# A change to a kernel

A Trainium2 kernel in Tile for eight cores. Each change is traced through the code before it is run; then its result is given, and at the end why.

## The inputs

From the reference program:

~~~python
kernel_name = 'mk_conv_seq_d1_conv_nchw512_372756'
_drawn_inputs = setup_float32
def setup_float32(seed: int = 0):
    np.random.seed(seed)
    _w = jnp.asarray
    def _rec_inputs():
        import jax
        import jax.numpy as jnp
        _gk = jax.random.key(0)
        x = 7.22e-05 + 1 * jax.random.normal(jax.random.fold_in(_gk, 1), (16, 512, 32, 32), jnp.float32)
        return x
    x = _rec_inputs()
    def _L0_conv_setup():
        import jax, jax.numpy as jnp
        import numpy as np
        NUM_GROUPS = 32
        EPS = 1e-06
        NUM_HEADS = 8
        def group_norm32(x, gamma, beta):
            b, c, h, w = x.shape
            xf = x.astype(jnp.float32).reshape(b, NUM_GROUPS, -1)
            mean = xf.mean(axis=-1, keepdims=True)
            var = xf.var(axis=-1, keepdims=True)
            xn = ((xf - mean) * jax.lax.rsqrt(var + EPS)).reshape(b, c, h, w)
            xn = xn * gamma[None, :, None, None] + beta[None, :, None, None]
            return xn.astype(x.dtype)
        key = jax.random.key(0)
        ks = jax.random.split(key, 4)
        b, c, h, w = (16, 512, 32, 32)
        x = jax.random.normal(ks[0], (b, c, h, w), dtype=jnp.float32)
        w_qkv = jax.random.normal(ks[1], (3 * c, c), dtype=jnp.float32) * (1.0 / np.sqrt(c))
        b_qkv = jnp.zeros((3 * c,), dtype=jnp.float32)
        w_proj = jax.random.normal(ks[2], (c, c), dtype=jnp.float32) * (1.0 / np.sqrt(c))
        b_proj = jnp.zeros((c,), dtype=jnp.float32)
        gamma = jnp.ones((c,), dtype=jnp.float32)
        beta = jnp.zeros((c,), dtype=jnp.float32)
        return {'x': x, 'w_qkv': w_qkv, 'b_qkv': b_qkv, 'w_proj': w_proj, 'b_proj': b_proj, 'gamma': gamma, 'beta': beta}
    _L0_conv_all = _L0_conv_setup()
    _L0_conv_in = {k: v for k, v in _L0_conv_all.items() if k in ('w_qkv', 'b_qkv', 'w_proj', 'b_proj', 'gamma', 'beta', )}
    del _L0_conv_all
    return {
        "x": x,
        "L0_conv_w_qkv": _L0_conv_in["w_qkv"],
        "L0_conv_b_qkv": _L0_conv_in["b_qkv"],
        "L0_conv_w_proj": _L0_conv_in["w_proj"],
        "L0_conv_b_proj": _L0_conv_in["b_proj"],
        "L0_conv_gamma": _L0_conv_in["gamma"],
        "L0_conv_beta": _L0_conv_in["beta"],
    }
def setup_float32(seed=0):
    import zlib
    import numpy as np
    out = dict(_drawn_inputs(seed))
    spreads = {'L0_conv_b_qkv': (0.0, 0.1),
     'L0_conv_b_proj': (0.0, 0.1),
     'L0_conv_gamma': (1.0, 0.2),
     'L0_conv_beta': (0.0, 0.1)}
    factors = {}
    for name, (base, spread) in spreads.items():
        noise = np.random.default_rng([zlib.crc32(name.encode()), seed]).standard_normal(out[name].shape)
        drawn = base * np.exp(spread * noise) if base else spread * noise
        out[name] = jnp.asarray(drawn.astype(out[name].dtype))
    for name, factor in factors.items():
        out[name] = (out[name] * factor).astype(out[name].dtype)
    return out
def setup_inputs():
    return {k: jnp.asarray(v).astype(jnp.bfloat16) for k, v in setup_float32(0).items()}
~~~

## The kernel

This version passes the check below.

~~~python
import concourse.bass as bass
import concourse.tile as tile
from concourse import mybir
from concourse.masks import make_identity
from concourse.libnrt import PhysicalAddress
from concourse.kernels.custom_comms.operand import get_peer_info
BF = mybir.dt.bfloat16
F32 = mybir.dt.float32
ACT = mybir.ActivationFunctionType
OP = mybir.AluOpType
ET = mybir.EngineType
L2P = {PhysicalAddress.from_phys(p).to_logical(): PhysicalAddress.from_phys(p) for p in range(128)}
NB = 2
NT = 4
HW = 1024
SCALE = 0.125
EPS = 1e-6
SLICES = {0: [(0, 512), (512, 512)], 1: [(0, 512), (512, 256), (768, 256)]}
def input_shard_spec():
    return {"x": (("core_a", "core_b", "hbm"), None, None, None)}
class Step:
    __slots__ = ("b", "si", "n0", "ns", "pair", "ms", "unit")
class Unit:
    __slots__ = ("b", "si", "n0", "ns", "pair", "steps", "idx", "ptiles")
def build_units():
    units = []
    for b in range(NB):
        combos = []
        for si, (n0, ns) in enumerate(SLICES[b]):
            for pair in range(4):
                combos.append((si, n0, ns, pair))
        for si, n0, ns, pair in combos:
            u = Unit()
            u.b, u.si, u.n0, u.ns, u.pair, u.idx = b, si, n0, ns, pair, len(units)
            u.steps = []
            u.ptiles = {}
            units.append(u)
    steps = []
    for u in units:
        per = 512 // u.ns
        for m0 in range(0, 8, per):
            s = Step()
            s.b, s.si, s.n0, s.ns, s.pair, s.unit = u.b, u.si, u.n0, u.ns, u.pair, u
            s.ms = list(range(m0, m0 + per))
            u.steps.append(len(steps))
            steps.append(s)
    return units, steps
def kernel(tc, ins, outs):
    nc = tc.nc
    out = outs[0]
    x, wqkv, bqkv = ins["x"], ins["L0_conv_w_qkv"], ins["L0_conv_b_qkv"]
    wproj, bproj = ins["L0_conv_w_proj"], ins["L0_conv_b_proj"]
    gamma, beta = ins["L0_conv_gamma"], ins["L0_conv_beta"]
    units, steps = build_units()
    pieces = [(b, si, n0, ns) for b in range(NB) for si, (n0, ns) in enumerate(SLICES[b])]
    land = {}
    for b, si, n0, ns in pieces:
        land[b, si] = nc.dram_tensor(f"land_{b}_{si}", [8, 128, NT * ns], BF)
    from contextlib import ExitStack
    with ExitStack() as st:
        def pool(name, bufs=1, **kw):
            return st.enter_context(tc.tile_pool(name=name, bufs=bufs, **kw))
        const = pool("const")
        psS = pool("psS", 2, space=bass.MemoryType.PSUM)
        psM = pool("psM", 4, space=bass.MemoryType.PSUM)
        ppool = pool("ppool", 34)
        work = pool("work", 2)
        opool = pool("opool", 3)
        xs = [const.tile([128, NT, HW], BF, name=f"x{b}") for b in range(NB)]
        xn = [const.tile([128, NT, HW], BF, name=f"xn{b}") for b in range(NB)]
        wT = const.tile([128, NT, 1536], BF, name="wT")
        wpT = const.tile([128, NT, 512], BF, name="wpT")
        qk = [[const.tile([128, 2, HW], BF, name=f"qk{b}_{p}") for p in range(4)] for b in range(NB)]
        vv = [[const.tile([128, 8, 65], BF, name=f"v{b}_{m}") for m in range(8)] for b in range(NB)]
        ident = const.tile([128, 128], BF, name="ident")
        gmat = const.tile([128, 128], F32, name="gmat")
        par = const.tile([24, 128], BF, name="par")
        parT = const.tile([128, 24], F32, name="parT")
        bvb = const.tile([128, 512], BF, name="bvb")
        rzall = const.tile([128, 128], F32, name="rzall")
        def xsrc(b, t):
            return x[b, t * 128:(t + 1) * 128].rearrange("p h w -> p (h w)")
        for t in range(NT):
            nc.sync.dma_start(out=xs[0][:, t], in_=xsrc(0, t))
        nc.gpsimd.dma_start(out=par[0:4], in_=gamma.rearrange("(t p) -> t p", p=128))
        nc.gpsimd.dma_start(out=par[4:8], in_=beta.rearrange("(t p) -> t p", p=128))
        nc.gpsimd.dma_start(out=par[8:12], in_=bproj.rearrange("(t p) -> t p", p=128))
        nc.gpsimd.dma_start(out=par[12:24], in_=bqkv.rearrange("(t p) -> t p", p=128))
        for k in range(NT):
            nc.sync.dma_start(out=wT[:, k, 0:1024], in_=wqkv[0:1024, k * 128:(k + 1) * 128], transpose=True)
        for k in range(NT):
            nc.sync.dma_start(out=wT[:, k, 1024:1536], in_=wqkv[1024:1536, k * 128:(k + 1) * 128], transpose=True)
        for k in range(NT):
            nc.sync.dma_start(out=wpT[:, k, :], in_=wproj[:, k * 128:(k + 1) * 128], transpose=True)
        nc.sync.dma_start(out=bvb[:], in_=bqkv[1024:1536].rearrange("(a n) -> a n", a=1).to_broadcast([128, 512]))
        nc.sync.dma_start(out=xs[1][:], in_=x[1].rearrange("(t p) h w -> p t (h w)", p=128))
        st.enter_context(tc.manual_schedule(engines={ET.PE, ET.DVE, ET.Activation, ET.Pool}))
        make_identity(nc, ident[:])
        nc.gpsimd.memset(gmat[:], 1.0 / 16)
        nc.gpsimd.affine_select(out=gmat[:].rearrange("p (g j) -> p g j", j=16), in_=gmat[:].rearrange("p (g j) -> p g j", j=16),
                                pattern=[[-16, 8], [0, 16]], compare_op=OP.is_ge, fill=0.0, base=0, channel_multiplier=1)
        nc.gpsimd.affine_select(out=gmat[:].rearrange("p (g j) -> p g j", j=16), in_=gmat[:].rearrange("p (g j) -> p g j", j=16),
                                pattern=[[16, 8], [0, 16]], compare_op=OP.is_ge, fill=0.0, base=15, channel_multiplier=-1)
        for b in range(NB):
            for m in range(8):
                nc.gpsimd.memset(vv[b][m][:, :, 64:65], 1.0)
        def mm_tile(shape, dtype, name):
            return psM.tile(shape, dtype, name=name, tag="mm")
        wm = const.tile([128, 512], BF, name="wm")
        nc.vector.memset(wm[:], 0.0)
        epst = const.tile([128, 1], F32, name="epst")
        nc.vector.memset(epst[:], EPS)
        sq = const.tile([128, 1], F32, name="sq")
        nc.scalar.activation(sq[:], epst[:], ACT.Sqrt)
        def warm(n):
            wps = mm_tile([128, 512], F32, "wps")
            for i in range(n):
                nc.tensor.matmul(wps[:], wm[:, 0:128], wm[:], start=True, stop=True)
        warm(24)
        ptp = mm_tile([128, 24], BF, "ptp")
        nc.tensor.transpose(ptp[:], par[:], ident[0:24, 0:24])
        gT, bT, bpT, bqT = parT[:, 0:4], parT[:, 4:8], parT[:, 8:12], parT[:, 12:24]
        st2s = [const.tile([128, NT + 1, 2], F32, name=f"st2_{b}") for b in range(NB)]
        abt = [const.tile([128, 2, NT], F32, name=f"ab{b}") for b in range(NB)]
        def stat_tiles(b, halves):
            bss = {}
            for t, hs in halves:
                bss[t] = work.tile([128, 2, 6], F32, name=f"bs{t}")
                for h in hs:
                    nc.vector.bn_stats(bss[t][:, h], xs[b][:, t, h * 512:(h + 1) * 512])
            for t, hs in halves:
                nc.vector.bn_aggr(st2s[b][:, t], bss[t][:, 0:len(hs)].rearrange("p a f -> p (a f)"))
            for t, hs in halves:
                mt = st2s[b][:, t, 0:1]
                nc.vector.scalar_tensor_tensor(st2s[b][:, t, 1:2], mt, mt, st2s[b][:, t, 1:2], op0=OP.mult, op1=OP.add)
                if len(hs) == 1:
                    nc.vector.tensor_scalar(st2s[b][:, t], st2s[b][:, t], 0.5, None, op0=OP.mult)
        def stat_act(b, t, col, lo):
            junk = work.tile([128, HW], BF, name="junk")
            src = xs[b][:, t, lo:HW]
            nc.scalar.activation(junk[:, lo:HW], src, ACT.Identity, scale=1.0 / HW, accum_out=st2s[b][:, col, 0:1])
            nc.scalar.activation(junk[:, lo:HW], src, ACT.Square, scale=1.0 / 32, accum_out=st2s[b][:, col, 1:2])
        def stat_fin(b):
            st2 = st2s[b]
            gp = mm_tile([128, NT, 2], F32, "gp")
            nc.tensor.matmul(gp[:].rearrange("p t k -> p (t k)"), gmat[:], st2[:, 0:NT].rearrange("p t k -> p (t k)"), start=True, stop=(b == 1))
            if b == 0:
                nc.tensor.matmul(gp[:, NT - 1], gmat[:], st2[:, NT], start=False, stop=True)
            gs = work.tile([128, NT, 2], F32, name="gs")
            nc.vector.tensor_copy(gs[:], gp[:])
            var = work.tile([128, NT], F32, name="var")
            nc.vector.tensor_tensor(var[:], gs[:, :, 0], gs[:, :, 0], op=OP.mult)
            nc.vector.tensor_tensor(var[:], gs[:, :, 1], var[:], op=OP.subtract)
            rstd = work.tile([128, NT], F32, name="rstd")
            if b == 0:
                nc.vector.tensor_scalar(var[:], var[:], 0.0, None, op0=OP.max)
                nc.scalar.activation(rstd[:], var[:], ACT.Sqrt, bias=epst[:])
                nc.vector.reciprocal(rstd[:], rstd[:])
            else:
                nc.vector.tensor_scalar(var[:], var[:], 0.0, EPS, op0=OP.max, op1=OP.add)
                ri = rstd[:].bitcast(mybir.dt.int32)
                nc.vector.tensor_scalar(ri, var[:].bitcast(mybir.dt.int32), 1, None, op0=OP.logical_shift_right)
                nc.vector.tensor_scalar(ri, ri, -1, 0x5F3759DF, op0=OP.mult, op1=OP.add)
                tmp = work.tile([128, NT], F32, name="tmp")
                for _ in range(3):
                    nc.gpsimd.tensor_tensor(tmp[:], rstd[:], rstd[:], op=OP.mult)
                    nc.gpsimd.tensor_tensor(tmp[:], tmp[:], var[:], op=OP.mult)
                    nc.gpsimd.tensor_scalar(tmp[:], tmp[:], -0.5, 1.5, op0=OP.mult, op1=OP.add)
                    nc.gpsimd.tensor_tensor(rstd[:], rstd[:], tmp[:], op=OP.mult)
            a, bb = abt[b][:, 0], abt[b][:, 1]
            eng = nc.vector if b == 0 else nc.gpsimd
            eng.tensor_tensor(a, rstd[:], gT, op=OP.mult)
            eng.tensor_tensor(bb, gs[:, :, 0], a, op=OP.mult)
            eng.tensor_tensor(bb, bT, bb, op=OP.subtract)
        def xnorm(b, t):
            a, bb = abt[b][:, 0], abt[b][:, 1]
            if b == 0 and t == 1:
                nc.scalar.activation(xn[b][:, t], xs[b][:, t], ACT.Identity, bias=bb[:, t:t + 1], scale=a[:, t:t + 1])
            elif b == 0:
                nc.vector.tensor_scalar(xn[b][:, t], xs[b][:, t], a[:, t:t + 1], bb[:, t:t + 1], op0=OP.mult, op1=OP.add)
            else:
                nc.gpsimd.tensor_scalar(xn[b][:, t], xs[b][:, t], a[:, t:t + 1], bb[:, t:t + 1], op0=OP.mult, op1=OP.add)
        stat_act(0, 1, 1, 0)
        stat_act(0, 3, 4, 512)
        stat_tiles(0, [(0, (0, 1)), (2, (0, 1)), (3, (0,))])
        nc.vector.tensor_copy(parT[:], ptp[:])
        stat_fin(0)
        warm(9)
        for t in (0, 2, 3, 1):
            xnorm(0, t)
        KORD = (0, 2, 3, 1)
        def f_qk(b, pair, which, half):
            def go():
                ps = mm_tile([128, 512], F32, "qkps")
                ot = which * 4 + pair
                for k in KORD:
                    nc.tensor.matmul(ps[:], wT[:, k, ot * 128:(ot + 1) * 128], xn[b][:, k, half * 512:(half + 1) * 512],
                                     start=(k == KORD[0]), stop=(k == KORD[-1]))
                nc.vector.tensor_scalar(qk[b][pair][:, which, half * 512:(half + 1) * 512], ps[:], bqT[:, ot:ot + 1], None, op0=OP.add)
            return go
        def f_v(b, m):
            def go():
                ps = mm_tile([128, 512], F32, "vps")
                for k in range(NT):
                    nc.tensor.matmul(ps[:], xn[b][:, k, m * 128:(m + 1) * 128], wT[:, k, 1024:1536],
                                     start=(k == 0), stop=(k == NT - 1))
                nc.vector.tensor_tensor(vv[b][m][:, :, 0:64], ps[:].rearrange("p (h d) -> p h d", d=64),
                                        bvb[:].rearrange("p (h d) -> p h d", d=64), op=OP.add)
            return go
        o_tiles = {}
        oT_tiles = {}
        avs = {}
        zoff = [0]
        def f_av(u, e, j):
            nt = u.ns // 128
            def go():
                if j == 0:
                    avs[u.idx, e] = mm_tile([128, 512], F32, "av")
                av = avs[u.idx, e]
                for m in range(8):
                    pt, off = u.ptiles[m]
                    nc.tensor.matmul(av[:, j * 65:(j + 1) * 65], pt[:, e, off + j * 128: off + (j + 1) * 128],
                                     vv[u.b][m][:, u.pair * 2 + e, :], start=(m == 0), stop=(m == 7))
                if j == nt - 1:
                    z0 = zoff[0]
                    zoff[0] += nt
                    if e == 0:
                        o_tiles[u.idx] = opool.tile([128, nt, 128], BF, name="o", tag="o")
                    rz = rzall[:, z0:z0 + nt].rearrange("p (n a) -> p n a", a=1)
                    avv = av[:, 0:nt * 65].rearrange("p (n d) -> p n d", d=65)
                    nc.vector.reciprocal(rz, avv[:, :, 64:65])
                    nc.vector.tensor_tensor(o_tiles[u.idx][:, :, e * 64:(e + 1) * 64], avv[:, :, 0:64],
                                            rz.to_broadcast([128, nt, 64]), op=OP.mult)
            return go
        def f_tr(u):
            nt = u.ns // 128
            def go():
                key = (u.b, u.si)
                if key not in oT_tiles:
                    oT_tiles[key] = opool.tile([128, 4, u.ns], BF, name=f"oT{u.ns}", tag="oT")
                tp = mm_tile([128, u.ns], BF, "trps")
                for j in range(nt):
                    nc.tensor.transpose(tp[:, j * 128:(j + 1) * 128], o_tiles[u.idx][:, j], ident[:])
                nc.vector.tensor_copy(oT_tiles[key][:, u.pair], tp[:])
            return go
        y_tiles = {}
        def f_proj(b, si, n0, ns, ct):
            def go():
                key = (b, si)
                if ct == 0:
                    y_tiles[key] = opool.tile([128, NT, ns], BF, name=f"y{ns}", tag="y")
                ps = mm_tile([128, ns], F32, "pjps")
                for k in range(NT):
                    nc.tensor.matmul(ps[:], wpT[:, k, ct * 128:(ct + 1) * 128], oT_tiles[key][:, k], start=(k == 0), stop=(k == NT - 1))
                nc.vector.scalar_tensor_tensor(y_tiles[key][:, ct], ps[:], bpT[:, ct:ct + 1], xs[b][:, ct, n0:n0 + ns], op0=OP.add, op1=OP.add)
                if ct == NT - 1:
                    send(b, si, n0, ns)
            return go
        piece_no = {(b, si): i for i, (b, si, _, _) in enumerate(pieces)}
        cc = st.enter_context(tc.collective(replica_groups=[list(range(8))], shared_outs=[l[:] for l in land.values()], sems=len(pieces)))
        first = [True]
        def send(b, si, n0, ns):
            recv = cc.sems[piece_no[b, si]]
            y = y_tiles[b, si]
            ld = land[b, si]
            for arm in tc.SwitchCoreId(engines=[ET.Pool, ET.SP], n=128):
                r = arm.logical % 8
                base = arm.logical - r
                if r != 0:
                    pi = get_peer_info(arm.pa, L2P[base])
                    cc.remote_dma(ld[r], y[:].rearrange("p t n -> p (t n)"), remote_sem=recv, pid=pi.peer_pid,
                                  routing_id=pi.peer_routing_id, dma_engine_mask=pi.peer_dma_mask)
                else:
                    if first[0]:
                        cc.wait_entry_barrier(synchronizes=[])
                    tot = sum(bin(get_peer_info(L2P[base + q], arm.pa).peer_dma_mask).count("1") for q in range(1, 8))
                    nc.sync.dma_start(out=out[b].rearrange("(t p) h w -> p t (h w)", p=128)[:, :, n0:n0 + ns], in_=y[:])
                    cc.wait_inc(recv, tot, acquire=[ld[:]])
                    for q in range(1, 8):
                        nc.sync.dma_start(out=out[q * 2 + b].rearrange("(t p) h w -> p t (h w)", p=128)[:, :, n0:n0 + ns],
                                          in_=ld[q].rearrange("p (t n) -> p t n", t=NT))
            first[0] = False
        MM = 0.263
        fill = []
        avq = []
        other = {}
        nsteps = len(steps)
        first_unit = {}
        for u in units:
            first_unit.setdefault((u.b, u.pair), u.steps[0])
        bstart = {0: 0, 1: min(u.steps[0] for u in units if u.b == 1)}
        vdone = [0, 0]
        def add(rel, dl, cost, fn, vb=None):
            fill.append([rel, dl, len(fill), cost, fn, vb])
        B1REL = 30
        half1 = {}
        for u in units:
            if u.n0 >= 512:
                half1.setdefault((u.b, u.pair), u.steps[0])
        for b in range(NB):
            for pair in range(4):
                st0 = first_unit[b, pair]
                for half in range(2):
                    for which in (1, 0):
                        if b == 0 and pair == 0 and half == 0:
                            continue
                        dl = half1[b, pair] - 3 if (half == 1 and which == 0) else st0 + 4 * half - 3
                        add(0 if b == 0 else B1REL, dl, 4 * MM, f_qk(b, pair, which, half))
            for m in range(8):
                add(0 if b == 0 else B1REL, bstart[b] + 10 + m, 4 * MM, f_v(b, m), b)
        lastu = {}
        for u in units:
            lastu[u.b, u.si] = u
            end = u.steps[-1] + 1
            nt = u.ns // 128
            n = len(u.steps)
            for e in range(2):
                for j in range(nt):
                    i = len(avq)
                    avq.append((end, i + (n + 2 if i >= 64 else max(16, min(24, 24 - (i - 16) * 8 // 24))), u, f_av(u, e, j), e == 1 and j == nt - 1))
        for t in range(NT):
            other.setdefault(12 + 3 * t, []).append(lambda t=t: stat_tiles(1, [(t, (0, 1))]))
        other.setdefault(24, []).append(lambda: stat_fin(1))
        for t in range(NT):
            other.setdefault(25, []).append(lambda t=t: xnorm(1, t))
        S = {}
        def emit_qk(s):
            stp = steps[s]
            t = psS.tile([128, 2, 512], F32, name="s", tag="s")
            S[s] = t
            for i, m in enumerate(stp.ms):
                for e in range(2):
                    q = qk[stp.b][stp.pair]
                    nc.tensor.matmul(t[:, e, i * stp.ns:(i + 1) * stp.ns], q[64 * e:64 * e + 64, 1, m * 128:(m + 1) * 128],
                                     q[64 * e:64 * e + 64, 0, stp.n0:stp.n0 + stp.ns], start=True, stop=True)
        def emit_exp(s):
            stp = steps[s]
            p = ppool.tile([128, 2, 512], BF, name="p", tag="p")
            nc.scalar.activation(p[:], S[s][:], ACT.Exp, scale=SCALE)
            for i, m in enumerate(stp.ms):
                stp.unit.ptiles[m] = (p, i * stp.ns)
        PAV, PQK, SW = 0.27, 0.27, 0.22
        future = {}
        for u in units:
            e = max(a[1] for a in avq if a[2] is u)
            future["tr", u.idx] = (e + 2, u.ns // 128 * 0.066)
            if lastu[u.b, u.si] is u:
                for ct in range(4):
                    future["pj", u.b, u.si, ct] = (e + 4 + ct * u.ns // 512, 4 * MM * u.ns / 512)
        def rate(s):
            items = [(a[1], PAV) for a in avq] + [(f[1], f[3]) for f in fill] + list(future.values())
            items.sort()
            best, w = 0.0, 0.0
            for d, c in items:
                w += c
                best = max(best, w / max(1, (min(d, nsteps) - s) // 2 + 1))
            return best
        later = []
        def emit_av(s):
            _, _, u, fn, last = avq.pop(0)
            later.append((1, fn))
            if last:
                d, c = future.pop(("tr", u.idx))
                add(s + 1, s + 2, c, f_tr(u))
                if lastu[u.b, u.si] is u:
                    for ct in range(4):
                        d, c = future.pop(("pj", u.b, u.si, ct))
                        add(s + 3, s + 4 + ct * u.ns // 512, c, f_proj(u.b, u.si, u.n0, u.ns, ct))
        for which in (1, 0):
            f_qk(0, 0, which, 0)()
        emit_qk(0)
        emit_qk(1)
        budget = 0.0
        for s in range(1, nsteps, 2):
            emit_exp(s - 1)
            emit_exp(s)
            budget = min(budget, 0.6) + rate(s)
            for q in (s - 1, s):
                for fn in other.pop(q, []):
                    fn()
            while True:
                cand = [f for f in fill if f[0] <= s]
                f = min(cand, key=lambda f: (f[1], f[2])) if cand else None
                a = avq[0] if avq and avq[0][0] <= s - 1 and vdone[avq[0][2].b] == 8 else None
                if f is not None and (f[1] <= s or (budget >= f[3] * 0.6 and not (a and a[1] <= f[1]))):
                    fill.remove(f)
                    if f[5] is not None:
                        vdone[f[5]] += 1
                    later.append((2 if f[3] < 0.4 else 0, f[4]))
                    budget -= f[3]
                elif a is not None and (a[1] <= s or budget >= PAV / 2):
                    emit_av(s)
                    budget -= PAV
                else:
                    break
            for _, fn in sorted(later, key=lambda it: it[0]):
                fn()
            later.clear()
            for q in (s + 1, s + 2):
                if q < nsteps:
                    emit_qk(q)
        while avq:
            emit_av(nsteps)
        for _, fn in later:
            fn()
        for f in sorted(fill, key=lambda f: (f[1], f[2])):
            f[4]()
~~~

## The check

Each version is built for the chip and then run in the instruction-level simulator with its race detector on. The run must end, and the outputs must be finite and agree with the reference within bounds. A version can fail by a data race, a semaphore race, a deadlock, NaN or inf, wrong values, a read of memory that it has not written, or a refusal by the build. The simulator fills memory that was never written with NaN and refuses most reads of bytes that still belong to an earlier tile. Tile gives a tile its slot at its first write; tiles of one tag take their slots in the order in which the code first writes them, while other ready work may be reordered; a deadlock over slots is found when the kernel is built. The race detector takes semaphore waits and drains, with what follows from them, as order. Queue order serves between TensorE's matmuls and transposes, except in the row-tile case below; on another engine it does not order a compute instruction's write after an earlier compute instruction's read, whatever the distance. It also counts as data races, when nothing orders them, two engines on one PSUM bank and 32-partition quadrant, reads included; two matmuls from different row tiles of one tiling mode into one bank and quadrant; and two Pool instructions in which different Q7 cores both read or both write the same 16 partitions, the cores being counted from each operand's start partition. A wait on an engine's compute instruction covers its earlier compute instructions. Most reads of SBUF or PSUM bytes last written under another tensor's name are refused, padding included.

## Change 1, to the kernel above

~~~diff
--- before.py
+++ after.py
@@ -198,39 +198,96 @@
                                      start=(k == KORD[0]), stop=(k == KORD[-1]))
                 nc.vector.tensor_scalar(qk[b][pair][:, which, half * 512:(half + 1) * 512], ps[:], bqT[:, ot:ot + 1], None, op0=OP.add)
             return go
-        def f_v(b, m):
-            def go():
-                ps = mm_tile([128, 512], F32, "vps")
-                for k in range(NT):
-                    nc.tensor.matmul(ps[:], xn[b][:, k, m * 128:(m + 1) * 128], wT[:, k, 1024:1536],
-                                     start=(k == 0), stop=(k == NT - 1))
+        sync = mybir.DependencyInfo(mybir.DependencyClass.Sync, mybir.DependencyReason.DATA)
+        fscr = const.tile([1, 1], F32, name="fscr")
+        def fence(mms):
+            f = nc.vector.memset(fscr[:], 0.0)
+            for m in mms:
+                tc.add_manual_dep(f.ins, m.ins.name, sync, reason="row tiles share a bank")
+            return f
+        def after(mm, f):
+            tc.add_manual_dep(mm.ins, f.ins.name, sync, reason="row tiles share a bank")
+        def f_pair(items, name):
+            state = {}
+            def go(ph):
+                if ph == 0:
+                    state["ps"] = [mm_tile([128, 512], F32, name) for _ in range(2)]
+                ps = state["ps"]
+                last = [None, None]
+                for ki in range(NT):
+                    for e in range(2):
+                        r = 64 * (e ^ ph)
+                        k, lhsT, rhs, ncol = items[e][0](ki)
+                        mm = nc.tensor.matmul(ps[e][:, 0:ncol], lhsT[r:r + 64], rhs[r:r + 64], start=(ph == 0 and ki == 0), stop=(ph == 1 and ki == NT - 1))
+                        last[e] = mm
+                        if ph == 1 and ki == 0:
+                            after(mm, state["fence"])
+                if ph == 0:
+                    state["fence"] = fence(last)
+                else:
+                    for e in range(2):
+                        items[e][1](ps[e])
+            return go
+        def i_qk(b, pair, which, half):
+            ot = which * 4 + pair
+            def mm(ki):
+                k = KORD[ki]
+                return k, wT[:, k, ot * 128:(ot + 1) * 128], xn[b][:, k, half * 512:(half + 1) * 512], 512
+            def ev(ps):
+                nc.vector.tensor_scalar(qk[b][pair][:, which, half * 512:(half + 1) * 512], ps[:], bqT[:, ot:ot + 1], None, op0=OP.add)
+            return mm, ev
+        def i_v(b, m):
+            def mm(k):
+                return k, xn[b][:, k, m * 128:(m + 1) * 128], wT[:, k, 1024:1536], 512
+            def ev(ps):
                 nc.vector.tensor_tensor(vv[b][m][:, :, 0:64], ps[:].rearrange("p (h d) -> p h d", d=64),
                                         bvb[:].rearrange("p (h d) -> p h d", d=64), op=OP.add)
-            return go
+            return mm, ev
         o_tiles = {}
         oT_tiles = {}
+        y_tiles = {}
+        zoff = [0]
+        def i_proj(b, si, n0, ns, ct):
+            key = (b, si)
+            def mm(k):
+                return k, wpT[:, k, ct * 128:(ct + 1) * 128], oT_tiles[key][:, k], ns
+            def ev(ps):
+                if ct == 0:
+                    y_tiles[key] = opool.tile([128, NT, ns], BF, name=f"y{ns}", tag="y")
+                nc.vector.scalar_tensor_tensor(y_tiles[key][:, ct], ps[:, 0:ns], bpT[:, ct:ct + 1], xs[b][:, ct, n0:n0 + ns], op0=OP.add, op1=OP.add)
+                if ct == NT - 1:
+                    send(b, si, n0, ns)
+            return mm, ev
         avs = {}
-        zoff = [0]
-        def f_av(u, e, j):
+        def f_av(u, ph, j):
             nt = u.ns // 128
             def go():
-                if j == 0:
-                    avs[u.idx, e] = mm_tile([128, 512], F32, "av")
-                av = avs[u.idx, e]
+                if ph == 0 and j == 0:
+                    avs[u.idx] = {"ps": [mm_tile([128, 512], F32, "av") for _ in range(2)]}
+                av = avs[u.idx]["ps"]
+                last = [None, None]
                 for m in range(8):
                     pt, off = u.ptiles[m]
-                    nc.tensor.matmul(av[:, j * 65:(j + 1) * 65], pt[:, e, off + j * 128: off + (j + 1) * 128],
-                                     vv[u.b][m][:, u.pair * 2 + e, :], start=(m == 0), stop=(m == 7))
-                if j == nt - 1:
+                    for e in range(2):
+                        r = 64 * (e ^ ph)
+                        mm = nc.tensor.matmul(av[e][:, j * 65:(j + 1) * 65], pt[r:r + 64, e, off + j * 128: off + (j + 1) * 128],
+                                              vv[u.b][m][r:r + 64, u.pair * 2 + e, :], start=(ph == 0 and m == 0 and j == 0),
+                                              stop=(ph == 1 and m == 7 and j == nt - 1))
+                        last[e] = mm
+                        if ph == 1 and m == 0 and j == 0:
+                            after(mm, avs[u.idx]["fence"])
+                if ph == 0 and j == nt - 1:
+                    avs[u.idx]["fence"] = fence(last)
+                if ph == 1 and j == nt - 1:
                     z0 = zoff[0]
-                    zoff[0] += nt
-                    if e == 0:
-                        o_tiles[u.idx] = opool.tile([128, nt, 128], BF, name="o", tag="o")
-                    rz = rzall[:, z0:z0 + nt].rearrange("p (n a) -> p n a", a=1)
-                    avv = av[:, 0:nt * 65].rearrange("p (n d) -> p n d", d=65)
-                    nc.vector.reciprocal(rz, avv[:, :, 64:65])
-                    nc.vector.tensor_tensor(o_tiles[u.idx][:, :, e * 64:(e + 1) * 64], avv[:, :, 0:64],
-                                            rz.to_broadcast([128, nt, 64]), op=OP.mult)
+                    zoff[0] += 2 * nt
+                    o_tiles[u.idx] = opool.tile([128, nt, 128], BF, name="o", tag="o")
+                    for e in range(2):
+                        rz = rzall[:, z0 + e * nt:z0 + (e + 1) * nt].rearrange("p (n a) -> p n a", a=1)
+                        avv = av[e][:, 0:nt * 65].rearrange("p (n d) -> p n d", d=65)
+                        nc.vector.reciprocal(rz, avv[:, :, 64:65])
+                        nc.vector.tensor_tensor(o_tiles[u.idx][:, :, e * 64:(e + 1) * 64], avv[:, :, 0:64],
+                                                rz.to_broadcast([128, nt, 64]), op=OP.mult)
             return go
         def f_tr(u):
             nt = u.ns // 128
@@ -238,23 +295,14 @@
                 key = (u.b, u.si)
                 if key not in oT_tiles:
                     oT_tiles[key] = opool.tile([128, 4, u.ns], BF, name=f"oT{u.ns}", tag="oT")
-                tp = mm_tile([128, u.ns], BF, "trps")
+                tp = [mm_tile([128, nt, 64], BF, "trps") for _ in range(2)]
                 for j in range(nt):
-                    nc.tensor.transpose(tp[:, j * 128:(j + 1) * 128], o_tiles[u.idx][:, j], ident[:])
-                nc.vector.tensor_copy(oT_tiles[key][:, u.pair], tp[:])
-            return go
-        y_tiles = {}
-        def f_proj(b, si, n0, ns, ct):
-            def go():
-                key = (b, si)
-                if ct == 0:
-                    y_tiles[key] = opool.tile([128, NT, ns], BF, name=f"y{ns}", tag="y")
-                ps = mm_tile([128, ns], F32, "pjps")
-                for k in range(NT):
-                    nc.tensor.matmul(ps[:], wpT[:, k, ct * 128:(ct + 1) * 128], oT_tiles[key][:, k], start=(k == 0), stop=(k == NT - 1))
-                nc.vector.scalar_tensor_tensor(y_tiles[key][:, ct], ps[:], bpT[:, ct:ct + 1], xs[b][:, ct, n0:n0 + ns], op0=OP.add, op1=OP.add)
-                if ct == NT - 1:
-                    send(b, si, n0, ns)
+                    for h in range(2):
+                        r = slice(64 * h, 64 * h + 64)
+                        nc.tensor.transpose(tp[h][:, j], o_tiles[u.idx][r, j], ident[r, r])
+                dst = oT_tiles[key][:, u.pair].rearrange("p (n h c) -> p n h c", h=2, c=64)
+                for h in range(2):
+                    nc.vector.tensor_copy(dst[:, :, h], tp[h][:])
             return go
         piece_no = {(b, si): i for i, (b, si, _, _) in enumerate(pieces)}
         cc = st.enter_context(tc.collective(replica_groups=[list(range(8))], shared_outs=[l[:] for l in land.values()], sems=len(pieces)))
@@ -298,31 +346,33 @@
             if u.n0 >= 512:
                 half1.setdefault((u.b, u.pair), u.steps[0])
         for b in range(NB):
+            need = {}
             for pair in range(4):
                 st0 = first_unit[b, pair]
-                for half in range(2):
-                    for which in (1, 0):
-                        if b == 0 and pair == 0 and half == 0:
-                            continue
-                        dl = half1[b, pair] - 3 if (half == 1 and which == 0) else st0 + 4 * half - 3
-                        add(0 if b == 0 else B1REL, dl, 4 * MM, f_qk(b, pair, which, half))
-            for m in range(8):
-                add(0 if b == 0 else B1REL, bstart[b] + 10 + m, 4 * MM, f_v(b, m), b)
+                need[pair, 1, 0] = need[pair, 0, 0] = st0
+                need[pair, 1, 1] = st0 + 4
+                need[pair, 0, 1] = half1[b, pair]
+            groups = [((0, 1, 0), (0, 0, 0)), ((0, 1, 1), (1, 1, 0)), ((1, 0, 0), (1, 1, 1)), ((2, 1, 0), (2, 0, 0)), ((2, 1, 1), (3, 1, 0)),
+                      ((3, 0, 0), (3, 1, 1)), ((0, 0, 1), (1, 0, 1)), ((2, 0, 1), (3, 0, 1))]
+            for g in groups[1 if b == 0 else 0:]:
+                add(0 if b == 0 else B1REL, min(need[k] for k in g) - 2, 4 * MM, f_pair([i_qk(b, *k) for k in g], "qkps"))
+            for m in range(0, 8, 2):
+                add(0 if b == 0 else B1REL, bstart[b] + 11 + m, 4 * MM, f_pair([i_v(b, m), i_v(b, m + 1)], "vps"), b)
         lastu = {}
         for u in units:
             lastu[u.b, u.si] = u
             end = u.steps[-1] + 1
             nt = u.ns // 128
             n = len(u.steps)
-            for e in range(2):
+            for ph in range(2):
                 for j in range(nt):
                     i = len(avq)
-                    avq.append((end, i + (n + 2 if i >= 64 else max(16, min(24, 24 - (i - 16) * 8 // 24))), u, f_av(u, e, j), e == 1 and j == nt - 1))
+                    avq.append((end, i + (n + 2 if i >= 64 else max(16, min(24, 24 - (i - 16) * 8 // 24))), u, f_av(u, ph, j), ph * nt + j))
         for t in range(NT):
-            other.setdefault(12 + 3 * t, []).append(lambda t=t: stat_tiles(1, [(t, (0, 1))]))
-        other.setdefault(24, []).append(lambda: stat_fin(1))
+            other.setdefault(5 + 2 * t, []).append(lambda t=t: stat_tiles(1, [(t, (0, 1))]))
+        other.setdefault(13, []).append(lambda: stat_fin(1))
         for t in range(NT):
-            other.setdefault(25, []).append(lambda t=t: xnorm(1, t))
+            other.setdefault(15, []).append(lambda t=t: xnorm(1, t))
         S = {}
         def emit_qk(s):
             stp = steps[s]
@@ -343,65 +393,95 @@
         future = {}
         for u in units:
             e = max(a[1] for a in avq if a[2] is u)
-            future["tr", u.idx] = (e + 2, u.ns // 128 * 0.066)
             if lastu[u.b, u.si] is u:
-                for ct in range(4):
-                    future["pj", u.b, u.si, ct] = (e + 4 + ct * u.ns // 512, 4 * MM * u.ns / 512)
+                for ct in range(0, 4, 2):
+                    future["pj", u.b, u.si, ct] = (e + 6 + ct * u.ns // 512, 4 * MM * u.ns / 512)
         def rate(s):
-            items = [(a[1], PAV) for a in avq] + [(f[1], f[3]) for f in fill] + list(future.values())
+            items = [(a[1], PAV) for a in avq] + list(future.values())
+            for f in fill:
+                items += [(f[1] - 2, f[3]), (f[1], f[3])]
+            items += [(s, o[3]) for o in opened]
             items.sort()
             best, w = 0.0, 0.0
             for d, c in items:
                 w += c
                 best = max(best, w / max(1, (min(d, nsteps) - s) // 2 + 1))
             return best
-        later = []
-        def emit_av(s):
-            _, _, u, fn, last = avq.pop(0)
-            later.append((1, fn))
-            if last:
-                d, c = future.pop(("tr", u.idx))
-                add(s + 1, s + 2, c, f_tr(u))
-                if lastu[u.b, u.si] is u:
-                    for ct in range(4):
-                        d, c = future.pop(("pj", u.b, u.si, ct))
-                        add(s + 3, s + 4 + ct * u.ns // 512, c, f_proj(u.b, u.si, u.n0, u.ns, ct))
+        opened = []
+        pend_tr = []
+        def unit_done(u, s):
+            pend_tr.append(u)
+            if lastu[u.b, u.si] is u:
+                for ct in range(0, 4, 2):
+                    d, c = future.pop(("pj", u.b, u.si, ct))
+                    add(s + 3, s + 4 + ct * u.ns // 512, c, f_pair([i_proj(u.b, u.si, u.n0, u.ns, ct + q) for q in range(2)], "pjps"))
         for which in (1, 0):
             f_qk(0, 0, which, 0)()
         emit_qk(0)
         emit_qk(1)
         budget = 0.0
-        for s in range(1, nsteps, 2):
-            emit_exp(s - 1)
-            emit_exp(s)
+        for s in range(1, nsteps + 20, 2):
+            drain = s >= nsteps
+            if not drain:
+                emit_exp(s - 1)
+                emit_exp(s)
+            elif not (avq or fill or opened or pend_tr):
+                break
             budget = min(budget, 0.6) + rate(s)
             for q in (s - 1, s):
                 for fn in other.pop(q, []):
                     fn()
+            fills, av, trs = [], [], []
+            while opened:
+                f = opened.pop(0)
+                fills.append((f, 1))
+                budget -= f[3]
+            trs = list(pend_tr)
+            pend_tr.clear()
+            nopen = 0
+            closed = False
             while True:
-                cand = [f for f in fill if f[0] <= s]
+                cand = [f for f in fill if f[0] <= s and nopen == 0 and len(fills) < 2]
                 f = min(cand, key=lambda f: (f[1], f[2])) if cand else None
-                a = avq[0] if avq and avq[0][0] <= s - 1 and vdone[avq[0][2].b] == 8 else None
-                if f is not None and (f[1] <= s or (budget >= f[3] * 0.6 and not (a and a[1] <= f[1]))):
+                a = avq[0] if avq and avq[0][0] <= s - 1 and vdone[avq[0][2].b] == 8 and not closed and len(av) < 6 else None
+                if f is not None and (drain or f[1] - 2 <= s or (budget >= f[3] * 0.6 and not (a and a[1] <= f[1] - 2))):
                     fill.remove(f)
-                    if f[5] is not None:
-                        vdone[f[5]] += 1
-                    later.append((2 if f[3] < 0.4 else 0, f[4]))
+                    fills.append((f, 0))
+                    nopen += 1
+                    opened.append(f)
                     budget -= f[3]
-                elif a is not None and (a[1] <= s or budget >= PAV / 2):
-                    emit_av(s)
+                elif a is not None and (drain or a[1] <= s or budget >= PAV / 2):
+                    avq.pop(0)
+                    av.append(a)
                     budget -= PAV
+                    if a[4] == 2 * a[2].ns // 128 - 1:
+                        closed = True
+                        unit_done(a[2], s)
                 else:
                     break
-            for _, fn in sorted(later, key=lambda it: it[0]):
-                fn()
-            later.clear()
+            nph = 0
+            while nph < len(av) and av[nph][4] < av[nph][2].ns // 128:
+                nph += 1
+            first_av = [] if trs else (av[:nph] if 0 < nph < len(av) else av)
+            rest_av = av if trs else (av[nph:] if 0 < nph < len(av) else [])
+            def do_fill(f, ph):
+                f[4](ph)
+                if ph == 1 and f[5] is not None:
+                    vdone[f[5]] += 2
+            for u in trs:
+                f_tr(u)()
+            if len(fills) == 2:
+                do_fill(*fills[0])
+                for a in av:
+                    a[3]()
+                do_fill(*fills[1])
+            else:
+                for a in first_av:
+                    a[3]()
+                for f in fills:
+                    do_fill(*f)
+                for a in rest_av:
+                    a[3]()
             for q in (s + 1, s + 2):
                 if q < nsteps:
                     emit_qk(q)
-        while avq:
-            emit_av(nsteps)
-        for _, fn in later:
-            fn()
-        for f in sorted(fill, key=lambda f: (f[1], f[2])):
-            f[4]()
~~~

### Trace

1. The hunks, in order.
 - `f_v` goes. `fscr`, `fence`, `after` and `f_pair` arrive. Each pair holds two psM "mm" tiles over two phases, with 64-row operands.
 - `i_qk`, `i_v` and `i_proj` supply operands and evictions. `f_qk` stays for the first two calls.
 - `f_av` is split by row phase: two "mm" tiles per unit and one start flag per bank.
 - `f_tr` uses two "mm" tiles and 64-row transposes.
 - The fill list becomes qk groups and v pairs. `stat_tiles(1)`, `stat_fin(1)` and `xnorm(1)` move to steps 5 to 15.
 - The emission loop is rewritten around `opened`, `pend_tr` and a drain of up to 20 steps.

2. Row tiles and banks. In `f_pair`, `r = 64 * (e ^ ph)`. Phase 0 writes ps[0] from rows 0-63 and ps[1] from rows 64-127; phase 1 swaps them. Each ps is [128,512] F32, 2048 bytes, one bank, so concurrent halves hit different banks. Does phase 1 hit a bank while the other row tile's phase 0 is in flight? The Trainium skill's PSUM page says different row tiles may not access one bank together and that software must synchronize them. `fence(last)` gives a DVE memset a Sync edge to both last matmuls; `after(mm, state["fence"])` puts one on the first phase-1 matmul of each e. Later phase-1 matmuls sit behind those in the PE queue. Both calls name the later instruction first, so the edges point the same way.

3. `f_av`. The fence is built at `ph == 0 and j == nt - 1` and waited at `ph == 1 and m == 0 and j == 0`, for both e. `last` holds the final j, which covers earlier PE work. Closed.

4. Accumulation bits. Start is true only at ph 0, m 0, j 0. It clears the bank's bits on all four quadrants, since M is 128. For j=1, columns 65-129 find clear bits and overwrite; m=1 then adds, and phase 1 adds on. Four j reach column 260, below 512. No second start hits that bank while it is open.

5. Slot reuse across row tiles. A pair's bank is freed by its eviction, which waits on phase 1. The `wps` tiles are never read: could a row-tile write follow them unordered? They are full-row matmuls, another tiling mode. Moreover `emit_qk(0)` waits for evictions of `f_qk` matmuls queued after `warm(9)`, before the first `f_pair`.

6. Transposes. `o_tiles[u.idx][r, j]` is [64,128] and `ident[r, r]` is [64,64] on the same partitions; the output `tp[h][:, j]` is [128,64] BF, of even length. h=0 and h=1 use separate banks. Token j*128 + 64h + c goes to `dst[:, :, h]` with "(n h c)". The values are right.

7. psM has 4 slots. Can live tiles exceed them? A fill between phases holds 2 and an open unit holds 2.
 - `closed` ends av selection at a unit's last item, so no unit is open when the next iteration emits its `f_tr`: 2 + 2.
 - With two fills, `do_fill(*fills[0])` frees 2, then av runs, then fills[1] takes 2.
 - With one fill and `trs`, `first_av` is empty, so order is tr, fill, av.
 - `stat_fin(1)` at s=13 takes one; v is not complete then, so no av is open.
Slots come from a free pool, so a long-lived av pair does not block others.

8. Are qk tiles written before `emit_qk` reads them? Batch 0 deadlines: 2, 6, 14, 18, 22, 30, 46 for groups, 11, 13, 15, 17 for v; one opens per iteration.
 - s=1 opens deadline 2; s=3 closes it, ahead of `emit_qk(4)`, which reads K half 1.
 - rate(3) is 2.1, so deadline 6 opens at s=3. Deadlines 11, 13, 14 and 15 follow at s=5, 7, 9 and 11 on budget.
 - At s=13 the budget is about 0.51 against 0.63, so 17 waits until s=15.
 - Deadline 18, (2,1,1) with (3,1,0), opens at s=17 and closes at s=19, before `emit_qk(20)`, its first reader. This is on the edge but in time.
 - Deadline 22 opens by s=21 and closes by 23, before step 24.

9. Batch 1's deadlines are 62, 66, 70, 75, 77, 78, 79, 81, 82, 86, 94, 102. Could projection fills crowd out 86, needed at step 88? Unit 7's av is due by 79, so its projections could fall at 83 and 85, ahead of 86. These groups are released at step 30, however, and `rate` counts both phases of each, so budget beyond the available av opens them early. The full budget run is not traced here, so some risk remains.

10. v and av. `vdone` rises by 2 at phase 1, and av items need 8. Batch 0 reaches 8 at s=17; av starts at s=19. Unit 0's av is due by 31, and the p slot of step 0 is reused by exp(34) at s=35. For unit k the bound is 8k+31 against 8k+35. Batch 1 is due sooner after each unit. No ring deadlock.

11. Buffers. `rzall`: 8 units of 8, 4 of 8 and 8 of 4 make 128 columns. `y_tiles` is created at ct 0, in the first pair, before ct 2-3 write and `send` runs. `f_tr` runs at s+2; projection is released at s+3, so taken at s+4.

12. Tail. The last unit ends at 128, av at 129, transposes 131, projections 133 to 137, within s=147 even with a small backlog. `xnorm(1)` at 15 precedes release at 30.

13. `fscr` is written only by DVE and never read; Tile tracks it. `f_pair` operands start at partitions 0 or 64 on both sides.

14. Weighing: no certain fault appears. The riskiest new access is the phase-1 matmul into a bank another row tile just wrote, closed by `after(mm, state["fence"])`. Next is a qk group emitted late in batch 1, which would read unwritten memory. A pass is forecast.

Verdict before the run: it passes the check (chance of passing: 77 in 100).

### Result

The version passed the check.

## Why change 1 passed

A near version deadlocked:

~~~text
concourse.bass_interp.DeadlockException: Deadlock detected!
Tile gp_748 (needed by I-749, InstMatmult from kernel.py::146) is waiting for a slot of tag 'mm' of pool 'psM' (bufs=4); all of that tag's slots are held by av_582, av_583, qkps_727, qkps_728.
If the tiles on a line above must be live at the same time, raise bufs= for their tag or give some of them another tag.
Core 0, ins I-751, InstTensorCopy from kernel.py::150 deadlocked waiting for instruction I-749, InstMatmult from kernel.py::146 to complete in instruction I-751
Core 0, ins I-753, InstTensorTensor from kernel.py::152 deadlocked waiting for instruction I-751, InstTensorCopy from kernel.py::150 to complete in instruction I-753
[cut]
~~~

From that version to this one:

~~~diff
--- before.py
+++ after.py
@@ -370,8 +370,8 @@
                     avq.append((end, i + (n + 2 if i >= 64 else max(16, min(24, 24 - (i - 16) * 8 // 24))), u, f_av(u, ph, j), ph * nt + j))
         for t in range(NT):
-            other.setdefault(12 + 3 * t, []).append(lambda t=t: stat_tiles(1, [(t, (0, 1))]))
-        other.setdefault(24, []).append(lambda: stat_fin(1))
+            other.setdefault(5 + 2 * t, []).append(lambda t=t: stat_tiles(1, [(t, (0, 1))]))
+        other.setdefault(13, []).append(lambda: stat_fin(1))
         for t in range(NT):
-            other.setdefault(25, []).append(lambda t=t: xnorm(1, t))
+            other.setdefault(15, []).append(lambda t=t: xnorm(1, t))
         S = {}
         def emit_qk(s):
~~~

PSUM slots were the tightest place. All of these tiles share tag "mm" of psM, which has 4 slots, and the near version's message names the four holders: `av_582`, `av_583`, `qkps_727`, `qkps_728`.

With change 1 both kinds of tile live across loop iterations: `f_pair` keeps two banks between phase 0 and phase 1, and an unfinished unit keeps two `av` banks. The near version ran `stat_fin(1)` under key 24, so at s=25. Its `gp` tile was then a fifth live tile. The loop calls `other` before the av and fill phases that would finish those four, and TensorE's order is fixed by `tc.manual_schedule`. The `gp` matmul therefore stood in front of the matmuls that had to free its slot.

This version uses `other.setdefault(13, [])`. At s=13 `vdone[0]` is still 4 when av items are chosen, because the third v pair closes later in that iteration and the last one at s=17, so `vdone[avq[0][2].b] == 8` admits none. Only the fill opened at s=11 holds banks: two, plus one for `gp`. Elsewhere `closed` keeps an open unit from meeting `f_tr`, and fills[0] closes before fills[1] opens.

The rule comes from the message and the scheduling code: live tiles of one tag must fit its slots at each point of the fixed order.

On a chip. No chip run of this version is shown, and a pass in the simulator leaves that open.

The trace in hindsight. Step 7 decided it: it counted the 4 slots and observed that `stat_fin(1)` at s=13 "takes one; v is not complete then, so no av is open", exactly the condition that the near version broke. Recounting gives the same deadlines, about 0.50 of budget at s=13 against 0.63, and 128 columns in `rzall`. Step 14 ranked the row-tile fence as riskiest, while the shown near failure was over slots. The pass settles, in the simulator, step 9's open doubt about group 86 before step 88, whose budget was left untraced, and the direction of the `add_manual_dep` edges.

To carry over. When a change makes tiles of one PSUM tag stay live across loop iterations, recount every other user of that tag at the iteration in which it is issued, including one-off work called ahead of the instructions that free the slots.
